# Windowed-attention transformer stacks with a chunked recurrent memory layer between them

A Trainium2 kernel in raw Bass, and a series of changes to it. Each change is traced through the code, then its result is given.

The kernel runs two stacks of six transformer layers on activations `x` kept in SBUF, and a memory module, processed in chunks of 16 steps, runs between the stacks. Each engine has its own program, and hand-counted semaphores order them; `Count` and `Chunk` turn layer, batch and chunk indices into the values to wait for. In a layer the sync queue loads weights through the two slots of `raw`, the scalar and vector engines split them into `wh` and `wl`, and the tensor engine projects, attends over windows and applies the feed-forward part through PSUM banks. In the memory module Pool prepares coefficients, the tensor and scalar engines form Gram matrices, the sync queue moves them to a batch-on-partitions layout, and the vector engine runs the recurrence. The vector engine also sets the constant columns of `xs`, `fs` and `v` at the start of each stack and counts them on `setup`.

## The inputs

The reference program's inputs, by name, type and shape:

~~~text
L0_attn_x: float32 [8, 256, 128]
L0_attn_norm_weight: float32 [128]
L0_attn_Wk: float32 [64, 128]
L0_attn_Wv: float32 [128, 128]
L0_attn_Wq: float32 [64, 128]
L0_attn_eta: float32 [64]
L0_attn_Wout: float32 [128, 128]
L0_ffn_Wqkv: float32 [6, 128, 3072]
L0_ffn_q_scale: float32 [6, 64]
L0_ffn_k_scale: float32 [6, 64]
L0_ffn_Wo: float32 [6, 1024, 128]
L0_ffn_ln_g: float32 [6, 128]
L0_ffn_ln_b: float32 [6, 128]
L0_ffn_W1: float32 [6, 128, 682]
L0_ffn_b1: float32 [6, 682]
L0_ffn_W2: float32 [6, 341, 128]
L0_ffn_b2: float32 [6, 128]
~~~

## The kernel

This version passes the check below. Parts that the changes do not touch are left out, as marked.

~~~python
from contextlib import ExitStack
import numpy as np
import concourse.bass as bass
from concourse import mybir
from concourse.alu_op_type import AluOpType as ALU
ACT = mybir.ActivationFunctionType
AX = mybir.AxisListType
F32 = mybir.dt.float32
F32R = mybir.dt.float32r
BF16 = mybir.dt.bfloat16
BATCH, SEQ, DIM = 8, 256, 128
LAYERS, HEADS, HEAD_DIM, WINDOW = 6, 16, 64, 32
INNER = HEADS * HEAD_DIM
PAIRS = HEADS // 2
UNITS = PAIRS // 2
FFN = int(DIM * 4 * 2 / 3)
CHUNKS = [(0, 128), (128, 128), (256, FFN - 256)]
TOKENS = BATCH * SEQ
WINDOWS = SEQ // WINDOW
PAD = WINDOW
VW = HEAD_DIM + 1
MASKED = -1e30
NORM_FLOOR = 1e-24
LN_SHIFT = 2.0 ** 20
SMALLS = 13
EPS = 1e-5
def tables():
# ... lines 28 to 49 left out
    mask = np.tile(mask.transpose(1, 0, 2)[:, :, None, :], (1, 1, 4, 1))
# ... lines 51 to 68 left out
MEM = 64
STEPS = 16
STEPS1 = STEPS + 1
MEM_SIZE = MEM * DIM
EPS_RMS, ETA_MIN = 1e-6, 1e-6
MEM_COLS = 2 * MEM + 2 * DIM + 2
GRAM = 2 * STEPS1 + STEPS
# ... lines 76 to 80 left out
CONST_COLS = MEAN0 + 128
class Count:
    def __init__(self, layer, stack):
        self.layer, self.stack = layer, stack
    def __call__(self, per, b, k):
        return self.layer * (per * BATCH) + (per * (BATCH * LAYERS * self.stack + b + 2) + k + 1)
    def x(self, b):
        return self.layer * BATCH + (BATCH * (LAYERS + 1) * self.stack + b + 1)
def build(nc, xT, w_qk, w_v, w_o, w_1, w_2, smalls, mem_w, consts, maskc, out, stacks=2, layers=LAYERS):
    x2 = nc.dram_tensor("x2", (DIM, TOKENS), F32, kind="Internal").ap()
    ctx = ExitStack()
    with ctx:
        def sb(name, shape, dt=F32):
            return ctx.enter_context(nc.sbuf_tensor(name, shape, dt))
        def ps(name, cols):
            return ctx.enter_context(nc.psum_tensor(name, [128, cols], F32))
        def sem(name):
            return ctx.enter_context(nc.semaphore(name))
# ... lines 99 to 118 left out
        def sb(name, shape, dt=F32):
            return ctx2.enter_context(nc.sbuf_tensor(name, shape, dt))
# ... lines 121 to 188 left out
        def chunk_buffers():
            alloc = ExitStack()
            def sb(name, shape):
                return alloc.enter_context(nc.sbuf_tensor(name, shape, F32))
# ... lines 193 to 216 left out
        NCH = SEQ // STEPS
# ... lines 218 to 228 left out
        ROOTS = 2 * STEPS
        ALL_X = BATCH * (layers + 1)
        class Chunk:
            def __init__(self, it, p):
                self.it, self.p = it, p
            def __call__(self, per, k, ahead=0):
                return self.it * (2 * per) + (per * (self.p + ahead + 2) + k + 1)
        def mid_sp(sp):
# ... lines 237 to 240 left out
            def gram(done):
                sp.wait_ge(gram_done, done(1, 0))
                for b in range(BATCH):
                    sp.dma_start(g.gram_b[b:b + 1, done.p, :, :], g.gram_s[:, GRAM * b:GRAM * b + GRAM]).then_inc(gram_in, 16)
            def start(done):
                sp.wait_ge(gp_done, done(2, 1))
                for b in range(BATCH):
                    sp.dma_start(g.gram_m[b:b + 1, :, 0:STEPS], g.gp_s[:, STEPS * b:STEPS * b + STEPS]).then_inc(start_in, 16)
                sp.dma_start(g.quad[:, 0:STEPS], g.hp_s[:, 0:BATCH * STEPS]).then_inc(start_in, 16)
                sp.dma_start(g.e_raw[:, :], g.hp_s[:, BATCH * STEPS:]).then_inc(start_in, 16)
            gram(Chunk(0, 0))
            with sp.Fori(0, NCH // 2) as it:
                for p in range(2):
                    start(Chunk(it, p))
                    d = Chunk(it, p)
                    sp.wait_ge(gram_done, d(1, 0, 1))
                    for b in range(BATCH):
                        sp.dma_start(g.gram_b[b:b + 1, 1 - p, :, :], g.gram_s[:, GRAM * b:GRAM * b + GRAM]).then_inc(gram_in, 16)
            sp.wait_ge(fin_dve, 8)
            sp.dma_start(x2, x[:, :]).then_inc(x2_out, 16)
            sp.wait_ge(x2_out, 16)
        def mid_pe(pe):
# ... lines 263 to 265 left out
            for c in range(4):
# ... lines 267 to 272 left out
                pe.wait_ge(mv, 8 * c + 4)
                pe.matmul(bank_r[0:64, :], wk_T, g.yn[:, cols], start=True, stop=True).then_inc(mp, 1)
                pe.matmul(bank_t[0:64, :], wq_T, g.yn[:, cols], start=True, stop=True).then_inc(mp, 1)
                pe.matmul(bank_m[:, :], wv_T, g.yn[:, cols], start=True, stop=True).then_inc(mp, 1)
            def prep(done, ahead):
                p = (done.p + ahead) % 2
                pe.wait_ge(prep_in, done(3, 2, ahead))
                pe.wait_ge(rows_done, done(2, 1, ahead - 1))
                for b in range(BATCH):
# ... lines 282 to 326 left out
            for c in range(4):
# ... lines 328 to 334 left out
                if c:
                    pe.wait_ge(fin_dve, 2 * c)
                pe.matmul(bank_r[:, :], wout_T, g.mem_T[:, :], start=True, stop=True).then_inc(fin_pe, 1)
        def mid_act(act):
            for s, per in ((rows_done, 2), (gram_done, 1), (gp_done, 2), (root_done, ROOTS)):
# ... lines 340 to 359 left out
            def prep_out(done, ahead, first=False):
                p = (done.p + ahead) % 2
                act.wait_ge(rows_full, done(2, 0, ahead))
                act.activation(g.v_rows[0:STEPS, p, :, :], bank_o[0:STEPS, :].rearrange("p (b f) -> p b f", b=BATCH), ACT.Copy)\
                    .then_inc(rows_done, 1)
                act.wait_ge(rows_full, done(2, 1, ahead))
                act.activation(g.ek_rows[0:STEPS, p, :, :], bank_t[0:STEPS, :].rearrange("p (b f) -> p b f", b=BATCH), ACT.Copy)\
                    .then_inc(rows_done, 1)
                act.wait_ge(gram_full, done(1, 0, ahead))
                if not first:
                    act.wait_ge(gram_in, 16 * BATCH * 1 + done.it * (2 * 16 * BATCH) + (16 * BATCH * (done.p + ahead - 1)))
                act.activation(g.gram_s[:, :], bank_m[0:STEPS1, 0:BATCH * GRAM], ACT.Copy).then_inc(gram_done, 1)
            act.wait_ge(mv, 32 + 16)
            prep_out(Chunk(0, 0), 0, True)
            with act.Fori(0, NCH // 2) as it:
                for p in range(2):
                    done = Chunk(it, p)
                    act.wait_ge(gp_full, done(1, 0))
                    act.wait_ge(start_in, it * (2 * 160) + 160 * p)
                    act.activation(g.gp_s[:, :], bank_r[0:STEPS1, 0:BATCH * STEPS], ACT.Copy).then_inc(gp_done, 1)
                    act.wait_ge(hp_full, done(1, 0))
                    act.activation(g.hp_s[:, :], bank_t[0:1, 0:2 * BATCH * STEPS], ACT.Copy).then_inc(gp_done, 1)
                    for i in range(STEPS):
                        act.wait_ge(want_root, done(ROOTS, 2 * i))
                        act.activation(g.w[:, i:i + 1], g.w2c[:, :], ACT.Sqrt).then_inc(root_done, 1)
                        act.wait_ge(want_root, done(ROOTS, 2 * i + 1))
                        act.activation(g.rt2[:, :], g.tau[:, :], ACT.Sqrt, scale=4.0).then_inc(root_done, 1)
                        if i == 4:
# ... lines 388 to 393 left out
        def mid_pool(pool):
# ... lines 395 to 398 left out
            PER = 12
            def prep(done, ahead, at, base):
                p = (done.p + ahead) % 2
                n = [0]
                def step(ins):
                    ins.then_inc(coef_step, 1)
                    n[0] += 1
                    pool.wait_ge(coef_step, base + n[0])
                pool.wait_ge(m_done, done(1, 0, ahead - 2))
                kc = g.kT[:, :, bass.ds(at, STEPS)]
                pool.tensor_copy(g.ke[:, p, :, 0:STEPS], kc).then_inc(prep_in, 1)
                pool.tensor_tensor(g.ke[:, p, :, STEPS:2 * STEPS], kc, g.eta[:, 0:1].unsqueeze(2).to_broadcast([MEM, BATCH, STEPS]),
                                   ALU.mult).then_inc(prep_in, 1)
                pool.wait_ge(prep_in, done(3, 1, ahead))
                pool.tensor_copy(g.vc[:, p, :, 0:STEPS], g.vT[:, :, bass.ds(at, STEPS)]).then_inc(prep_in, 1)
                pool.wait_ge(prep_in, done(3, 2, ahead))
                pool.wait_ge(gram_in, 16 * BATCH + done.it * (2 * 16 * BATCH) + 16 * BATCH * (done.p + ahead))
                gb = g.gram_b[:, p, :, :]
                kk, ee, vv = gb[:, 0:STEPS, 0:STEPS], gb[:, 0:STEPS, STEPS:2 * STEPS + 1], gb[:, 0:STEPS, 2 * STEPS + 1:]
                vdiag = gb.rearrange("b i m -> b (i m)")[:, 2 * STEPS + 1:2 * STEPS + 1 + (STEPS - 1) * (GRAM + 1) + 1:GRAM + 1]
                co = g.coef[:, p, :, :, :]
                full = [BATCH, STEPS, STEPS1, STEPS]
                step(pool.tensor_tensor(co[:, :, :, 0:STEPS], kk.unsqueeze(2).to_broadcast(full),
                                        vv.unsqueeze(3).to_broadcast(full), ALU.mult))
                step(pool.tensor_tensor(g.ab[:, :, :], ee, vv, ALU.mult))
                step(pool.tensor_tensor(co[:, :, :, STEPS], g.ab[:, :, :], g.cvec[:, :].unsqueeze(1).to_broadcast([BATCH, STEPS, STEPS1]),
                                        ALU.mult))
                step(pool.tensor_tensor(g.lin[:, p, :, 0:STEPS], kk, kk, ALU.add))
                step(pool.tensor_tensor(g.sqr[:, p, :, 0:STEPS], kk, kk, ALU.mult))
                step(pool.tensor_tensor(g.sqr[:, p, :, 0:STEPS], g.sqr[:, p, :, 0:STEPS],
                                        vdiag.unsqueeze(2).to_broadcast([BATCH, STEPS, STEPS]), ALU.mult))
                abdiag = g.ab[:, :, :].rearrange("b i l -> b (i l)")[:, 0:(STEPS - 1) * (STEPS1 + 1) + 1:STEPS1 + 1]
                step(pool.tensor_tensor(g.sqr[:, p, :, STEPS], abdiag, g.cvec[:, STEPS:].to_broadcast([BATCH, STEPS]), ALU.mult))
                step(pool.tensor_tensor(g.kap2[:, p, :], gb[:, STEPS, 0:STEPS], gb[:, STEPS, 0:STEPS], ALU.add))
                pool.tensor_tensor(g.sigh[:, p, :], gb[:, 0:STEPS, GRAM - 1], g.half[:, :].to_broadcast([BATCH, STEPS]), ALU.mult).then_inc(coef_done, 1)
                pool.wait_ge(coef_done, done(1, 0, ahead))
                return n[0]
# ... lines 436 to 439 left out
        def mid_dve(dve):
            for s, per in ((want_root, ROOTS), (yt_done, 1), (ysq_done, 2), (cf_done, 2), (scaled_done2, 1), (m_done, 1)):
                dve.sem_inc(s, 2 * per)
            for c in range(4):
# ... lines 444 to 461 left out
                for r, (bank, dst) in enumerate(((bank_r, g.kT), (bank_t, g.qT))):
                    dve.wait_ge(ma, 9 * c + 7 + r)
                    dve.scalar_tensor_tensor(out=dst[:, 2 * c:2 * c + 2, 0:SEQ], in0=bank[0:64, :].rearrange("p (b t) -> p b t", b=2),
                                             scalar=0.0, in1=g.neg[:, r, :].rearrange("p (b t) -> p b t", b=2),
                                             op0=ALU.max, op1=ALU.add).then_inc(mv, 1)
            dve.wait_ge(ma, 36)
            dve.scalar_tensor_tensor(out=g.eta[:, :], in0=eta_in, scalar=-1.0, in1=eta_in, op0=ALU.mult, op1=ALU.max).then_inc(mv, 1)
            dve.wait_ge(mv, 32 + 1)
            dve.tensor_scalar(g.eta[:, :], g.eta[:, :], ETA_MIN, None, ALU.max).then_inc(mv, 1)
            dve.memset(g.kT[:, :, SEQ:], 0.0).then_inc(mv, 1)
            dve.memset(g.vT[:, :, SEQ:], 0.0).then_inc(mv, 1)
            dve.memset(g.ke[:, :, :, 2 * STEPS:], 1.0).then_inc(mv, 1)
            dve.memset(g.vc[:, :, :, STEPS:], 1.0).then_inc(mv, 1)
            dve.memset(g.ek_rows[:, :, :, :], 1.0).then_inc(mv, 1)
            dve.memset(g.v_rows[:, :, :, :], 1.0).then_inc(mv, 1)
            dve.memset(g.lin[:, :, :, STEPS:], 1.0).then_inc(mv, 1)
            dve.memset(g.cvec[:, 0:STEPS], 2.0 / MEM_SIZE).then_inc(mv, 1)
            dve.memset(g.cvec[:, STEPS:], 1.0 / MEM_SIZE).then_inc(mv, 1)
# ... lines 480 to 485 left out
            def chunk(done, base):
                p, n = done.p, [0]
                def step(ins, wait=True):
                    ins.then_inc(dve_step, 1)
                    n[0] += 1
                    if wait:
                        dve.wait_ge(dve_step, base + n[0])
                def stt(out, in0, scalar, in1, op0, op1):
                    return dve.scalar_tensor_tensor(out=out, in0=in0, scalar=scalar, in1=in1, op0=op0, op1=op1)
                dve.wait_ge(y_full, done(1, 0))
                dve.tensor_copy(g.yt[:, :, :], bank_c[:, 0:2 * STEPS * BATCH].rearrange("p (b j) -> p b j", b=BATCH)).then_inc(yt_done, 1)
                dve.wait_ge(yt_done, done(1, 0))
                dve.tensor_tensor(g.ysq[:, 0, :, :], g.yt[:, :, 0:STEPS], g.yt[:, :, 0:STEPS], ALU.mult).then_inc(ysq_done, 1)
                dve.tensor_tensor(g.ysq[:, 1, :, :], g.yt[:, :, STEPS:], g.vc[:, p, :, 0:STEPS], ALU.mult).then_inc(ysq_done, 1)
                step(stt(g.quad[:, STEPS:], g.nd[:, :], -1.0, g.itau[:, :], ALU.mult, ALU.mult))
                step(dve.memset(g.gram_m[:, STEPS, STEPS:], 0.0), False)
                step(dve.memset(g.tau[:, :], 1.0), False)
                step(dve.memset(g.rt2[:, :], 2.0), False)
                dve.wait_ge(start_in, done.it * (2 * 160) + 160 * (p + 1))
                step(dve.tensor_scalar(g.gram_m[:, 0:STEPS, STEPS], g.e_raw[:, :], 2.0 / MEM_SIZE, None, ALU.mult))
                dve.wait_ge(coef_done, done(1, 0))
                mean = g.gram_m[:, STEPS, STEPS:]
                for i in range(STEPS):
                    now, nxt_ = slice(i, i + 1), slice(i + 1, STEPS1)
                    step(dve.tensor_tensor(g.lv[:, :], g.lin[:, p, i, :], g.gram_m[:, i, :], ALU.mult), False)
                    step(dve.tensor_tensor(g.u2[:, :], mean, g.kap2[:, p, now], ALU.mult))
                    step(stt(g.pn[:, :], g.sigh[:, p, now], g.u2[:, :], g.gram_m[:, i, now], ALU.mult, ALU.subtract), False)
                    step(stt(g.s1[:, :], g.u2[:, :], float(DIM // 4), g.gram_m[:, STEPS, now], ALU.mult, ALU.subtract))
# ... lines 514 to 517 left out
                    step(stt(g.w2_[:, :], g.pn[:, :], g.rt2[:, :], g.s3[:, :], ALU.mult, ALU.add))
                    dve.tensor_scalar(g.w2c[:, :], g.w2_[:, :], 0.0, None, ALU.max).then_inc(want_root, 1)
                    dve.wait_ge(root_done, done(ROOTS, 2 * i))
                    w = g.w[:, now]
# ... lines 522 to 550 left out
            for c in range(4):
                cols = slice(512 * c, 512 * c + 512)
                dve.wait_ge(fin_pe, 2 * c + 2)
                dve.tensor_tensor(x[:, cols], x[:, cols], bank_r[:, :], ALU.add).then_inc(fin_dve, 1)
                dve.wait_ge(fin_dve, 2 * c + 1)
                dve.tensor_tensor(x[:, cols], x[:, cols], g.x1[:, cols], ALU.add).then_inc(fin_dve, 1)
        NCONV = 4
        block = ctx.enter_context(nc.Block())
        def layer_of(layer, stack):
            return layer + LAYERS * stack
        @block.sync
        def _(sp):
            sp.dma_start(x[:, :], xT).then_inc(x_in, 16)
            sp.dma_start(memw[:, :], mem_w).then_inc(memw_in, 16)
            sp.dma_start(const[:, :], consts).then_inc(const_in, 16)
            sp.dma_start(maskf[:, :], maskc).then_inc(const_in, 16)
            for stack in range(stacks):
                if stack:
                    mid_sp(sp)
                with sp.Fori(0, layers) as layer:
                    done = Count(layer, stack)
                    nth = layer_of(layer, stack)
                    for c in range(NCONV):
                        sp.wait_ge(wl_done, nth * NCONV + max(0, c - 1))
                        sp.dma_start(raw[:, c % 2, :], w_qk[layer, :, c * INNER:(c + 1) * INNER]).then_inc(raw_in[c % 2], 16)
                        if c == 1:
                            sp.wait_ge(v_full, done(8, -1, 7))
                            sp.dma_start(wv[:, :], w_v[layer]).then_inc(wv_in, 16)
                            sp.wait_ge(x_ready, done.x(7))
                            sp.dma_start(small[:, :], smalls[layer]).then_inc(small_in, 16)
                    sp.dma_start(wo[:, :, :], w_o[layer].rearrange("(c p) n -> p c n", p=128)).then_inc(wo_in, 16)
                    sp.dma_start(w1[:, :], w_1[layer]).then_inc(w1_in, 16)
                    sp.dma_start(w2[:, 0:2, :], w_2[layer, 0:256, :].rearrange("(c p) n -> p c n", p=128)).then_inc(w1_in, 16)
                    sp.dma_start(w2[0:FFN - 256, 2, :], w_2[layer, 256:FFN, :]).then_inc(w1_in, 16)
            for c in range(4):
                cols = slice(512 * c, 512 * c + 512)
                if c:
                    sp.wait_ge(end_dve, c)
                sp.dma_start(xo[:, :], (x2 if stacks > 1 else xT)[:, cols]).then_inc(xo_in, 16)
            for c in range(4):
                cols = slice(512 * c, 512 * c + 512)
# ... lines 592 to 595 left out
        def _(pe):
# ... lines 597 to 599 left out
            pe.wait_ge(const_in, 32)
            pe.wait_ge(setup, 5)
            def project(done, b, u, kind, which, bank, full):
                p = b % 2
                n = 2 * u + kind
                if kind == 0:
                    if which == 0:
                        pe.wait_ge(rq_done, done(4, b, u - 1))
                    else:
                        pe.wait_ge(kn_done, done(4, b, u - 1))
                else:
                    pe.wait_ge(prod_done, done(16, b, 4 * u + which))
                    if which == 0:
                        pe.wait_ge(sq_done, done(8, b, 2 * u))
                sec = 2 * kind + which
                for a in range(2):
                    w = slice(sec * INNER + (2 * u + a) * 128, sec * INNER + (2 * u + a + 1) * 128)
                    dst = bank[:, a * SEQ:(a + 1) * SEQ]
                    pe.matmul(dst, wh[:, w], xh[:, p, :], start=True, stop=False)
                    pe.matmul(dst, wl[:, w], xh[:, p, :], start=False, stop=False)
                    last = pe.matmul(dst, wh[:, w], xl[:, p, :], start=False, stop=True)
                last.then_inc(full, 1)
            def values(done, b, w, before):
                p = b % 2
                before()
                for e in range(2):
                    last = pe.matmul(bank_m[64 * e:64 * e + 64, :], xs[:, p, w * WINDOW:w * WINDOW + 64],
                                     wv[:, :].rearrange("p (c e d) -> p e c d", e=2, d=HEAD_DIM)[:, e, :, :],
                                     start=True, stop=True)
                last.then_inc(v_full, 1)
            def norms(done, b, u):
                pe.wait_ge(sq_done, done(8, b, 2 * u + 1))
                pe.wait_ge(prod_done, done(16, b, 4 * u + 2))
                for a in range(2):
                    for kind in range(2):
                        last = pe.matmul(bank_c[32 * kind:32 * kind + 32, 0:SEQ], head_sum[:, a, :], sq[:, kind, a, :],
                                         start=(a == 0), stop=(a == 1))
                last.then_inc(nsum_full, 1)
            def spread_norms(done, b, u):
                pe.wait_ge(rnorm_done, done(4, b, u))
                pe.wait_ge(prod_done, done(16, b, 4 * u + 3))
                for a in range(2):
                    last = pe.matmul(bank_r[:, a * SEQ:(a + 1) * SEQ], spread[32:64, a, :], rnorm[32:64, :],
                                     start=True, stop=True)
                last.then_inc(spread_full, 1)
                for j in range(2):
                    last = pe.transpose(bank_c[:, SEQ + 32 * j:SEQ + 32 * j + 32], rnorm[0:32, 128 * j:128 * j + 128],
                                        ident[0:32, 0:32])
                last.then_inc(rqt_full, 1)
            def scores(done, b, i):
                p, j, oct_ = b % 2, i // 2, i % 2
                half = 256 * (i % 2)
                pe.wait_ge(kn_done, done(4, b, 2 * oct_ + 1))
                pe.wait_ge(qadd_done, done(4, b, 2 * oct_ + 1))
                pe.wait_ge(diff_done, done(4, b, i - 2))
# ... lines 655 to 668 left out
                last.then_inc(s_full, 1)
            def probs_T(done, b, i):
                pe.wait_ge(prob_done, done(4, b, i))
                pe.wait_ge(ot_done, done(4, b, i - 1))
                for c in range(4):
                    last = pe.transpose(bank_t[:, 128 * c:128 * c + 128], prob[:, i % 2, 128 * c:128 * c + 128], ident)
                last.then_inc(pt_full, 1)
            def attend(done, b, i):
                p, j, oct_ = b % 2, i // 2, i % 2
                pe.wait_ge(setup, 5)
                pe.wait_ge(pt_done, done(4, b, i))
                pe.wait_ge(v_done, done(8, b, 4 * j + 3))
                pe.wait_ge(o_done, done(4, b, i - 1))
                for c in range(4):
                    for g in range(4):
                        for e in range(2):
                            rows = slice(64 * e, 64 * e + 64)
                            last = pe.matmul(bank_o[32 * g:32 * g + 32, 512 * e + VW * c:512 * e + VW * c + VW],
                                             probT[rows, i % 2, 128 * c + 32 * g:128 * c + 32 * g + 32],
                                             v[rows, p, 4 * j + g, 4 * oct_ + c, :], start=True, stop=True)
                last.then_inc(o_full, 1)
            def out_T(done, b, i):
                pe.wait_ge(o_done, done(4, b, i))
                pe.wait_ge(pt_done, done(4, b, i))
                for c in range(4):
                    last = pe.transpose(bank_t[:, 128 * c:128 * c + 128], o[:, i % 2, 128 * c:128 * c + 128], ident)
                last.then_inc(ot_full, 1)
# ... lines 696 to 718 left out
            for stack in range(stacks):
# ... lines 720 to 727 left out
                                pe.wait_ge(fin_dve, 8)
                            else:
                                pe.wait_ge(x_in, 16)
                            src = x[:, c * 512:c * 512 + 512]
                        else:
                            pe.wait_ge(pro_act, (stack * 4 + c) * 3 + 1)
                            src = sq[:, 0, :, :].rearrange("p a t -> p (a t)")
                        pe.matmul(bank_c[:, :], mean_w, src, start=True, stop=True).then_inc(pro_pe, 1)
                pe.wait_ge(pro_dve, (stack * 4 + 4) * 2)
                pe.wait_ge(setup, 5 + 3 * stack)
                with pe.Fori(0, layers) as layer:
                    done = Count(layer, stack)
                    nth = layer_of(layer, stack)
                    used = {"m": None}
                    def m_free():
                        if used["m"] is None:
                            pe.wait_ge(x_ready, done.x(7))
                        else:
                            pe.wait_ge(*used["m"])
                    def V(b, w):
                        values(done, b, w, m_free)
                        used["m"] = (v_done, done(8, b, w))
                    def F(b, step):
                        ffn(done, b, step, m_free)
                        used["m"] = [(x1_done, done(1, b, 0)), (fc_done, done(1, b, 0)), (fl_done, done(1, b, 0)),
                                     (hid_done, done(3, b, 0)), (hid_done, done(3, b, 1)), (hid_done, done(3, b, 2)),
                                     (x_ready, done.x(b + BATCH))][step]
                    for b in range(-1, BATCH + 1):
# ... lines 756 to 758 left out
                        for i in range(4):
# ... lines 760 to 764 left out
                                out_T(done, b, i - 1)
                            elif i == 0 and prev is not None:
                                out_T(done, prev, 3)
                            if nxt is not None:
                                if i == 0:
                                    pe.wait_ge(xl_done, done(1, nxt, 0))
                                    if nxt == 0:
                                        pe.wait_ge(wv_in, nth * 16 + 16)
                                if nxt == 0:
                                    pe.wait_ge(wl_done, nth * NCONV + (2 if i == 0 else 4))
                                project(done, nxt, i, 0, 0, bank_c, c_full)
                                project(done, nxt, i, 0, 1, bank_r, r_full)
                                V(nxt, 2 * i)
                                if nxt == 0:
                                    pe.wait_ge(wl_done, nth * NCONV + 4)
                                project(done, nxt, i, 1, 0, bank_c, c_full)
                                project(done, nxt, i, 1, 1, bank_r, r_full)
                                V(nxt, 2 * i + 1)
                                norms(done, nxt, i)
                            if att:
                                probs_T(done, b, i)
                            if prev is not None:
                                if i == 0:
                                    if prev == 0:
                                        pe.wait_ge(wo_in, nth * 16 + 16)
                                        pe.wait_ge(w1_in, nth * 48 + 48)
                                F(prev, [0, 2, 4, 6][i])
                            if nxt is not None:
# ... lines 793 to 796 left out
        def _(act):
# ... lines 798 to 802 left out
            for stack in range(stacks):
# ... lines 804 to 814 left out
                with act.Fori(0, layers) as layer:
                    done = Count(layer, stack)
                    nth = layer_of(layer, stack)
                    def to_xh(b):
                        act.wait_ge(xs_done, done(2, b, 1))
                        act.wait_ge(r_full, done(8, b - 2, 7))
                        act.activation(xh[:, b % 2, :], xs[:, b % 2, PAD:], ACT.Copy).then_inc(xh_done, 1)
                    def square(b, u, kind):
                        act.wait_ge(c_full, done(8, b, 2 * u + kind))
                        if kind == 0:
                            act.wait_ge(nsum_full, done(4, b, u - 1))
                        act.activation(sq[:, kind, :, :], bank_c[:, :].rearrange("p (a t) -> p a t", a=2), ACT.Square)\
                            .then_inc(sq_done, 1)
                    def values_out(b, w):
                        act.wait_ge(v_full, done(8, b, w))
                        act.wait_ge(o_full, done(4, b - 2, 3))
                        act.activation(v[:, b % 2, w, :, 0:HEAD_DIM], bank_m[:, :].rearrange("p (c d) -> p c d", d=HEAD_DIM),
                                       ACT.Copy).then_inc(v_done, 1)
                    def rnorms(b, u):
                        act.wait_ge(clamp_done, done(4, b, u))
                        act.activation(nlog[:, :], nsum[:, :], ACT.Ln).then_inc(log_done, 1)
                        act.wait_ge(log_done, done(4, b, u))
                        act.wait_ge(rqt_full, done(4, b, u - 1))
                        act.activation(rnorm[:, :], nlog[:, :], ACT.Exp, bias=norm_bias, scale=-0.5).then_inc(rnorm_done, 1)
                    def exps(b, i):
                        act.wait_ge(scaled_done, done(4, b, i))
                        act.wait_ge(pt_full, done(4, b, i - 2))
                        act.activation(prob[:, i % 2, :], diff[:, i % 2, :], ACT.Exp).then_inc(prob_done, 1)
                    def probs_out(b, i):
                        act.wait_ge(pt_full, done(4, b, i))
                        act.wait_ge(o_full, done(4, b, i - 2))
                        act.activation(probT[:, i % 2, :], bank_t[:, :], ACT.Copy).then_inc(pt_done, 1)
                    def out_out(b, i):
                        act.wait_ge(ot_full, done(4, b, i))
                        act.wait_ge(f_full, done(7, b - 1, 0))
                        j, oct_ = i // 2, i % 2
                        act.activation(oT[:, 4 * oct_:4 * oct_ + 4, 128 * j:128 * j + 128],
                                       bank_t[:, :].rearrange("p (c t) -> p c t", c=4), ACT.Copy).then_inc(ot_done, 1)
                    def gelu(b, c):
                        n = CHUNKS[c][1]
                        act.wait_ge(f_full, done(7, b, 3 + c))
                        act.wait_ge(hid_done, done(3, b, c - 1))
                        act.activation(gl[0:n, :], bank_m[0:n, SEQ:2 * SEQ], ACT.Gelu, bias=small[0:n, 10 + c:11 + c])\
                            .then_inc(gelu_done, 1)
                    def fvar(b):
                        act.wait_ge(f_full, done(7, b, 2))
                        act.activation(fl[:, :], bank_m[:, 0:SEQ], ACT.Ln, bias=eps).then_inc(fl_done, 1)
                        act.wait_ge(fl_done, done(1, b, 0))
                        act.wait_ge(fm_done, done(1, b - 1, 0))
                        act.activation(fr[:, :], fl[:, :], ACT.Exp, scale=-0.5).then_inc(fr_done, 1)
                    act.preload_act_table_set("natural_log_exp_and_others")
                    act.wait_ge(r_full, done(8, -1, 7))
                    for c in range(NCONV):
                        act.wait_ge(raw_in[c % 2], nth * 32 + 16 * (c // 2 + 1))
                        act.activation(wh[:, c * INNER:(c + 1) * INNER], raw[:, c % 2, :], ACT.Copy).then_inc(wh_done, 1)
                        if c == 0:
# ... lines 871 to 903 left out
                                    act.preload_act_table_set("natural_log_exp_and_others")
                            if i == 1 and b + 2 < BATCH:
                                to_xh(b + 2)
        @block.vector
        def _(dve):
            for s, per in ((prod_done, 16), (clamp_done, 4), (rq_done, 4), (kn_done, 4), (max_done, 4), (diff_done, 4),
                           (rsum_done, 4), (o_done, 4), (xl_done, 1), (x1_done, 1), (fs_done, 2), (fc_done, 1),
                           (fm_done, 1), (fn_done, 1), (hid_done, 3), (xs_done, 2)):
                dve.sem_inc(s, 2 * per)
            dve.wait_ge(const_in, 32)
            dve.tensor_copy(identb[:, :], ident).then_inc(setup, 1)
            dve.tensor_copy(mask[:, :, :], maskf[:, :].rearrange("p (f n) -> p f n", f=2)).then_inc(setup, 1)
            dve.wait_ge(setup, 2)
            for stack in range(stacks):
                if stack:
                    mid_dve(dve)
                    dve.wait_ge(coef_done, NCH + 3)
                    dve.wait_ge(rows_done, 2 * (NCH + 3))
                    dve.wait_ge(gram_done, NCH + 3)
                    dve.wait_ge(gram_in, 16 * BATCH * (NCH + 1))
                    dve.wait_ge(fin_act, 4)
                dve.memset(xs[:, :, 0:PAD + 1], 0.0).then_inc(setup, 1)
                dve.memset(fs[:, 0:1], 0.0).then_inc(setup, 1)
                dve.memset(v[:, :, :, :, HEAD_DIM:VW], 1.0).then_inc(setup, 1)
                dve.wait_ge(setup, 5 + 3 * stack)
                for c in range(TOKENS // 512):
                    at = stack * 4 + c
                    xc = x[:, c * 512:c * 512 + 512]
                    dve.wait_ge(pro_pe, at * 2 + 1)
                    if c == 0:
                        dve.wait_ge(*((x2_out, 16) if stack else (x_in, 16)))
                    dve.tensor_tensor(xc, xc, bank_c[:, :], ALU.subtract).then_inc(pro_dve, 1)
                    dve.wait_ge(pro_act, at * 3 + 3)
# ... lines 937 to 940 left out
                with dve.Fori(0, layers) as layer:
                    done = Count(layer, stack)
                    nth = layer_of(layer, stack)
                    def shift_tokens(b):
                        dve.wait_ge(x_ready, done.x(b))
                        dve.wait_ge(v_full, done(8, b - 2, 7))
                        dve.wait_ge(xl_done, done(1, b - 2, 0))
                        p = b % 2
                        dve.tensor_copy(xs[0:64, p, PAD:], x[0:64, SEQ * b:SEQ * b + SEQ]).then_inc(xs_done, 1)
                        dve.tensor_copy(xs[64:128, p, PAD + 1:], x[64:128, SEQ * b:SEQ * b + SEQ - 1]).then_inc(xs_done, 1)
                    def to_xl(b):
                        dve.wait_ge(xh_done, done(1, b, 0))
                        dve.tensor_tensor(xl[:, b % 2, :], xs[:, b % 2, PAD:], xh[:, b % 2, :].bitcast(F32), ALU.subtract)\
                            .then_inc(xl_done, 1)
                    def product(b, u, kind, which):
                        bank, full = ((bank_c, c_full), (bank_r, r_full))[which]
                        dve.wait_ge(full, done(8, b, 2 * u + kind))
                        if which == 0:
                            dve.wait_ge(sq_done, done(8, b, 2 * u + kind))
                            dve.wait_ge((qadd_done, kadd_done)[kind], done(4, b, u - 1))
                        table = rots[:, 2 * kind + which, :].unsqueeze(1).to_broadcast([128, 2, SEQ])
                        dve.tensor_tensor(prod[:, 2 * kind + which, :, :], bank[:, :].rearrange("p (a t) -> p a t", a=2),
                                          table, ALU.mult).then_inc(prod_done, 1)
                    def clamp(b, u):
                        dve.wait_ge(nsum_full, done(4, b, u))
                        dve.wait_ge(log_done, done(4, b, u - 1))
                        dve.tensor_scalar(nsum[:, :], bank_c[0:64, 0:SEQ], NORM_FLOOR, LN_SHIFT, ALU.max, ALU.mult)\
                            .then_inc(clamp_done, 1)
                    def norms_out(b, u):
                        dve.wait_ge(spread_full, done(4, b, u))
                        dve.wait_ge(kadd_done, done(4, b, u))
                        ku = k[:, b % 2, 2 * u:2 * u + 2, :]
                        dve.tensor_tensor(ku, ku, bank_r[:, :].rearrange("p (a t) -> p a t", a=2), ALU.mult)\
                            .then_inc(kn_done, 1)
                        dve.wait_ge(rqt_full, done(4, b, u))
                        if u == 0:
                            dve.wait_ge(scaled_done, done(4, b - 2, 3))
                        dve.tensor_copy(rq[:, b % 2, :, 4 * u:4 * u + 4],
                                        bank_c[:, SEQ:SEQ + 64].rearrange("p (j h) -> p j h", j=2)[:, :, 0:4])\
                            .then_inc(rq_done, 1)
                    def shift_scores(b, i):
                        half = 256 * (i % 2)
                        s4 = bank_s[:, :].rearrange("p (e n) -> p e n", e=2)[:, :, half:half + 256]\
                            .rearrange("p e (c k) -> p e c k", c=4)
                        m = smax[:, i % 2, :].rearrange("p (e c) -> p e c", e=2)
                        dve.wait_ge(s_full, done(4, b, i))
                        dve.tensor_reduce(m, s4, AX.X, ALU.max).then_inc(max_done, 1)
                        dve.wait_ge(max_done, done(4, b, i))
                        dve.wait_ge(prob_done, done(4, b, i - 2))
                        d = diff[:, i % 2, :].rearrange("p (c e k) -> p e c k", c=4, e=2)
# ... lines 991 to 994 left out
                    def out_norm(b, i):
# ... lines 996 to 999 left out
                        dve.wait_ge(o_done, done(4, b, i - 1))
                        dve.reciprocal(r, o4[:, :, :, HEAD_DIM]).then_inc(rsum_done, 1)
                        dve.wait_ge(rsum_done, done(4, b, i))
                        dve.wait_ge(ot_full, done(4, b, i - 2))
# ... lines 1004 to 1008 left out
                    def ffn(b, step):
                        xb = x[:, SEQ * b:SEQ * b + SEQ]
                        dve.wait_ge(f_full, done(7, b, step))
                        if step == 0:
                            dve.tensor_tensor(xb, xb, bank_m[:, 0:SEQ], ALU.add).then_inc(x1_done, 1)
                            dve.wait_ge(x1_done, done(1, b, 0))
                            dve.tensor_copy(fs[0:64, :], xb[0:64, :]).then_inc(fs_done, 1)
                            dve.tensor_copy(fs[64:128, 1:], xb[64:128, 0:SEQ - 1]).then_inc(fs_done, 1)
                        elif step == 1:
                            dve.wait_ge(fs_done, done(2, b, 1))
                            dve.tensor_tensor(fc[:, :], fs[:, :], bank_m[:, 0:SEQ], ALU.subtract).then_inc(fc_done, 1)
                        elif step == 2:
                            dve.wait_ge(fr_done, done(1, b, 0))
# ... lines 1022 to 1025 left out
                        elif step < 6:
                            c, n = step - 3, CHUNKS[step - 3][1]
                            dve.wait_ge(gelu_done, done(3, b, c))
                            dve.scalar_tensor_tensor(out=hid[0:n, c, :], in0=bank_m[0:n, 0:SEQ], scalar=small[0:n, 7 + c:8 + c],
                                                     in1=gl[0:n, :], op0=ALU.add, op1=ALU.mult).then_inc(hid_done, 1)
                        else:
                            dve.scalar_tensor_tensor(out=xb, in0=bank_m[:, 0:SEQ], scalar=small[:, 6:7], in1=xb,
                                                     op0=ALU.add, op1=ALU.add).then_inc(x_ready, 1)
                    shift_tokens(0)
                    dve.wait_ge(small_in, nth * 16 + 16)
                    for t in range(4):
                        dve.tensor_scalar(rots[:, t, :], rot[:, t, :], small[:, t:t + 1], None, ALU.mult).then_inc(rots_done, 1)
                    for c in range(NCONV):
                        dve.wait_ge(wh_done, nth * NCONV + c + 1)
                        sec = slice(c * INNER, (c + 1) * INNER)
                        dve.tensor_tensor(wl[:, sec], raw[:, c % 2, :], wh[:, sec].bitcast(F32), ALU.subtract)\
                            .then_inc(wl_done, 1)
                        if c == 0:
                            to_xl(0)
                    dve.wait_ge(rots_done, nth * 4 + 4)
                    for b in range(-1, BATCH + 1):
                        nxt = b + 1 if b + 1 < BATCH else None
# ... lines 1048 to 1085 left out
                    def scale_scores(b, i):
                        pool.wait_ge(diff_done, done(4, b, i))
                        if i < 2:
                            pool.wait_ge(rq_done, done(4, b, 3))
                        d = diff[:, i % 2, :].rearrange("p (h k) -> p h k", k=64)
                        r = rq[:, b % 2, i // 2, 8 * (i % 2):8 * (i % 2) + 8].unsqueeze(2).to_broadcast([128, 8, 64])
                        pool.tensor_tensor(d, d, r, ALU.mult).then_inc(scaled_done, 1)
                    def rotate(b, u, kind):
                        pool.wait_ge(prod_done, done(16, b, 4 * u + 2 * kind + 1))
                        pool.wait_ge(s_full, done(4, b - 2, 3))
                        dst = (q, k)[kind][:, b % 2, 2 * u:2 * u + 2, :]
                        pool.tensor_tensor(dst, prod[:, 2 * kind, :, :], prod[:, 2 * kind + 1, :, :], ALU.add)\
                            .then_inc((qadd_done, kadd_done)[kind], 1)
# ... lines 1099 to 1110 left out
    def swapped(w, axis):
        parts = np.split(w, w.shape[axis] // half, axis)
        return np.concatenate([parts[i ^ 1] for i in range(len(parts))], axis)
# ... lines 1114 to 1133 left out
def kernel(**inputs):
# ... lines 1135 to 1138 left out
    for name, a in layout(inputs).items():
        a = np.ascontiguousarray(a)
        arrays[f"in_{name}"] = a
        args.append(nc.dram_tensor(f"in_{name}", a.shape, mybir.dt.from_np(a.dtype), kind="ExternalInput").ap())
    args.append(nc.dram_tensor("out", (DIM, TOKENS), F32, kind="ExternalOutput").ap())
# ... lines 1144 to 1147 left out
~~~

## The check

Each version is built for the chip and then run in the instruction-level simulator with its race detector on. The run must end, and the outputs must be finite and agree with the reference within bounds. A version can fail by a data race (a PSUM bank conflict among them), a semaphore race, a deadlock, NaN or inf, wrong values, a read of memory that it has not written, or a refusal by the build. The simulator fills memory that was never written with NaN and refuses most reads of bytes that still belong to an earlier tile.

## Change 1, to the kernel above

~~~diff
--- before.py
+++ after.py
@@ -407,8 +407,7 @@
                 pool.wait_ge(m_done, done(1, 0, ahead - 2))
                 kc = g.kT[:, :, bass.ds(at, STEPS)]
                 pool.tensor_copy(g.ke[:, p, :, 0:STEPS], kc).then_inc(prep_in, 1)
-                pool.tensor_tensor(g.ke[:, p, :, STEPS:2 * STEPS], kc, g.eta[:, 0:1].unsqueeze(2).to_broadcast([MEM, BATCH, STEPS]),
-                                   ALU.mult).then_inc(prep_in, 1)
+                pool.tensor_scalar(g.ke[:, p, :, STEPS:2 * STEPS], kc, g.eta[:, 0:1], None, ALU.mult).then_inc(prep_in, 1)
                 pool.wait_ge(prep_in, done(3, 1, ahead))
                 pool.tensor_copy(g.vc[:, p, :, 0:STEPS], g.vT[:, :, bass.ds(at, STEPS)]).then_inc(prep_in, 1)
                 pool.wait_ge(prep_in, done(3, 2, ahead))
@@ -423,7 +422,7 @@
                 step(pool.tensor_tensor(g.ab[:, :, :], ee, vv, ALU.mult))
                 step(pool.tensor_tensor(co[:, :, :, STEPS], g.ab[:, :, :], g.cvec[:, :].unsqueeze(1).to_broadcast([BATCH, STEPS, STEPS1]),
                                         ALU.mult))
-                step(pool.tensor_tensor(g.lin[:, p, :, 0:STEPS], kk, kk, ALU.add))
+                step(pool.tensor_scalar(g.lin[:, p, :, 0:STEPS], kk, 2.0, None, ALU.mult))
                 step(pool.tensor_tensor(g.sqr[:, p, :, 0:STEPS], kk, kk, ALU.mult))
                 step(pool.tensor_tensor(g.sqr[:, p, :, 0:STEPS], g.sqr[:, p, :, 0:STEPS],
                                         vdiag.unsqueeze(2).to_broadcast([BATCH, STEPS, STEPS]), ALU.mult))
~~~

Two `pool.tensor_tensor` calls in `prep` become `pool.tensor_scalar`: the second half of `g.ke` is scaled by `g.eta[:, 0:1]` as a per-partition scalar, and `g.lin` becomes `kk` times 2.0. Two things are to be checked: whether each new call writes the same elements with the same values as the old one, and whether the counts on `prep_in` and `coef_step` still match their waits.

`kc` is `g.kT[:, :, bass.ds(at, STEPS)]`, 64 partitions of 8 × 16 elements, and the output `g.ke[:, p, :, STEPS:2 * STEPS]` has the same shape. The old call broadcast `g.eta[:, 0:1]` over those 128 elements of each partition. The new one passes the same [64, 1] column as a scalar, one value per partition, so each element is the same fp32 product. The read of `g.eta` stays at the same point of the Pool program and crosses no wait. `kk` is 8 partitions of 16 × 16; `kk` times 2.0 and `kk` plus `kk` are the same exact doubling, written to the same `g.lin[:, p, :, 0:STEPS]`.

The new `g.ke` call carries one `.then_inc(prep_in, 1)`. `done(3, 1, ahead)` still counts two calls of the chunk and `done(3, 2, ahead)` three. The `g.lin` call stays inside `step`, the fourth of eight, so `coef_step` rises by eight per chunk and `n[0]` returns 8. Pool waits on that step before the `g.sigh` call raises `coef_done`, after which the vector engine reads `g.lin`.

Verdict: it passes the check.

Result: the version passed the check.

## Change 2, to the kernel above

~~~diff
--- before.py
+++ after.py
@@ -249,6 +249,7 @@
                 sp.dma_start(g.quad[:, 0:STEPS], g.hp_s[:, 0:BATCH * STEPS]).then_inc(start_in, 16)
                 sp.dma_start(g.e_raw[:, :], g.hp_s[:, BATCH * STEPS:]).then_inc(start_in, 16)
             gram(Chunk(0, 0))
+            sp.sem_inc(start_in, 1)
             with sp.Fori(0, NCH // 2) as it:
                 for p in range(2):
                     start(Chunk(it, p))
@@ -375,7 +376,7 @@
                 for p in range(2):
                     done = Chunk(it, p)
                     act.wait_ge(gp_full, done(1, 0))
-                    act.wait_ge(start_in, it * (2 * 160) + 160 * p)
+                    act.wait_ge(start_in, it * (2 * 160) + 160 * p + 1)
                     act.activation(g.gp_s[:, :], bank_r[0:STEPS1, 0:BATCH * STEPS], ACT.Copy).then_inc(gp_done, 1)
                     act.wait_ge(hp_full, done(1, 0))
                     act.activation(g.hp_s[:, :], bank_t[0:1, 0:2 * BATCH * STEPS], ACT.Copy).then_inc(gp_done, 1)
@@ -501,7 +502,7 @@
                 step(dve.memset(g.gram_m[:, STEPS, STEPS:], 0.0), False)
                 step(dve.memset(g.tau[:, :], 1.0), False)
                 step(dve.memset(g.rt2[:, :], 2.0), False)
-                dve.wait_ge(start_in, done.it * (2 * 160) + 160 * (p + 1))
+                dve.wait_ge(start_in, done.it * (2 * 160) + 160 * (p + 1) + 1)
                 step(dve.tensor_scalar(g.gram_m[:, 0:STEPS, STEPS], g.e_raw[:, :], 2.0 / MEM_SIZE, None, ALU.mult))
                 dve.wait_ge(coef_done, done(1, 0))
                 mean = g.gram_m[:, STEPS, STEPS:]
@@ -571,7 +572,7 @@
                     done = Count(layer, stack)
                     nth = layer_of(layer, stack)
                     for c in range(NCONV):
-                        sp.wait_ge(wl_done, nth * NCONV + max(0, c - 1))
+                        sp.wait_ge(wl_done, nth * NCONV + max(0, c - 1) + 1)
                         sp.dma_start(raw[:, c % 2, :], w_qk[layer, :, c * INNER:(c + 1) * INNER]).then_inc(raw_in[c % 2], 16)
                         if c == 1:
                             sp.wait_ge(v_full, done(8, -1, 7))
@@ -771,12 +772,12 @@
                                     if nxt == 0:
                                         pe.wait_ge(wv_in, nth * 16 + 16)
                                 if nxt == 0:
-                                    pe.wait_ge(wl_done, nth * NCONV + (2 if i == 0 else 4))
+                                    pe.wait_ge(wl_done, nth * NCONV + (2 if i == 0 else 4) + 1)
                                 project(done, nxt, i, 0, 0, bank_c, c_full)
                                 project(done, nxt, i, 0, 1, bank_r, r_full)
                                 V(nxt, 2 * i)
                                 if nxt == 0:
-                                    pe.wait_ge(wl_done, nth * NCONV + 4)
+                                    pe.wait_ge(wl_done, nth * NCONV + 4 + 1)
                                 project(done, nxt, i, 1, 0, bank_c, c_full)
                                 project(done, nxt, i, 1, 1, bank_r, r_full)
                                 V(nxt, 2 * i + 1)
@@ -910,6 +911,7 @@
                            (rsum_done, 4), (o_done, 4), (xl_done, 1), (x1_done, 1), (fs_done, 2), (fc_done, 1),
                            (fm_done, 1), (fn_done, 1), (hid_done, 3), (xs_done, 2)):
                 dve.sem_inc(s, 2 * per)
+            dve.sem_inc(wl_done, 1)
             dve.wait_ge(const_in, 32)
             dve.tensor_copy(identb[:, :], ident).then_inc(setup, 1)
             dve.tensor_copy(mask[:, :, :], maskf[:, :].rearrange("p (f n) -> p f n", f=2)).then_inc(setup, 1)
~~~

The change adds one increment to `start_in` in `mid_sp` and one to `wl_done` in the vector block, and raises the shown waits on both semaphores by one. Two things are to be checked: whether every wait on `start_in` and `wl_done` still stands for the same completed work, and whether the first raised wait on each semaphore can be met by an increment that does not depend on it.

`start` issues eight transfers into `g.gram_m`, one into `g.quad` and one into `g.e_raw`: 10 × 16 = 160 per chunk. With one count added first, n landed chunks leave 160n + 1. The scalar wait asks exactly that, and the vector wait `160 * (p + 1) + 1` adds the whole current chunk. A later `start` cannot fill in, because its `gp_done` count is raised after that scalar wait. `wl_done` gains four per layer plus the one seed. The raised waits therefore still stand for `max(0, c - 1)` subtractions on the sync queue, and for two or four before `project`.

The scalar engine's first raised wait asks for 1. The sync queue adds it after `gram(Chunk(0, 0))`, which needs `gram_done` at 3, and `prep_out(Chunk(0, 0), 0, True)` supplies that before the scalar loop.

On `wl_done` the sync queue first asks for 1, and `dve.sem_inc(wl_done, 1)` precedes `dve.wait_ge(const_in, 32)`. Loads 0 and 1 ask for 1, loads 2 and 3 for 2 and 3. Subtractions then bring the counts 3 and 5 without any `project`.

Verdict: it passes the check.

Result: the version passed the check.

## Change 3, to the kernel above

~~~diff
--- before.py
+++ after.py
@@ -675,7 +675,6 @@
                 last.then_inc(pt_full, 1)
             def attend(done, b, i):
                 p, j, oct_ = b % 2, i // 2, i % 2
-                pe.wait_ge(setup, 5)
                 pe.wait_ge(pt_done, done(4, b, i))
                 pe.wait_ge(v_done, done(8, b, 4 * j + 3))
                 pe.wait_ge(o_done, done(4, b, i - 1))
@@ -734,7 +733,6 @@
                             src = sq[:, 0, :, :].rearrange("p a t -> p (a t)")
                         pe.matmul(bank_c[:, :], mean_w, src, start=True, stop=True).then_inc(pro_pe, 1)
                 pe.wait_ge(pro_dve, (stack * 4 + 4) * 2)
-                pe.wait_ge(setup, 5 + 3 * stack)
                 with pe.Fori(0, layers) as layer:
                     done = Count(layer, stack)
                     nth = layer_of(layer, stack)
~~~

The change removes two tensor-engine waits on `setup`, one at the head of `attend` and one before the layer loop of each stack. Two things are to be checked: whether the memset of the last column of `v` is still ordered before the `attend` matmuls in each stack, and whether the memset of the `xs` padding is still ordered before the `values` matmuls through the wait on `pro_dve`.

`setup` counts two `tensor_copy` calls and three memsets per stack, all on the vector engine. The tensor block keeps its early `pe.wait_ge(setup, 5)`, which needs both copies and all three memsets of stack 0, so `v[:, :, :, :, HEAD_DIM:VW]` is set before any `attend` there. In stack 1 the vector engine itself passes `dve.wait_ge(setup, 5 + 3 * stack)`, which is 8, only after that stack's three memsets have completed. Its prologue increments of `pro_dve` come after that wait. The tensor engine's `pe.wait_ge(pro_dve, (stack * 4 + 4) * 2)` asks for 16 before the layer loop, where every `attend` lies. The removed wait in `attend` asked only for 5, a count already held.

`values` reads `xs[:, p, w * WINDOW:w * WINDOW + 64]`, so window 0 takes the padding columns 0 to 31. It too runs only inside the layer loop. The chain is memset of `xs`, vector wait on `setup` at 5 or 8, `pro_dve` increments, tensor wait for 8 or 16, then `values`. Each link is a retained line in each stack.

Verdict: it passes the check.

Result: the version passed the check.

## Change 4, to the kernel above

~~~diff
--- before.py
+++ after.py
@@ -249,6 +249,7 @@
                 sp.dma_start(g.quad[:, 0:STEPS], g.hp_s[:, 0:BATCH * STEPS]).then_inc(start_in, 16)
                 sp.dma_start(g.e_raw[:, :], g.hp_s[:, BATCH * STEPS:]).then_inc(start_in, 16)
             gram(Chunk(0, 0))
+            sp.sem_inc(start_in, 1)
             with sp.Fori(0, NCH // 2) as it:
                 for p in range(2):
                     start(Chunk(it, p))
~~~

The change adds one increment of `start_in` on the sync queue after `gram(Chunk(0, 0))` and leaves every wait on that semaphore as it was. Two things are to be checked: whether the vector engine's wait on `start_in` still implies that all of a chunk's `start` transfers have landed, and whether the scalar engine's wait still implies that `g.gp_s` and `g.hp_s` have been read before it overwrites them.

One `start` call issues eight transfers into `g.gram_m`, one into `g.quad` and one into `g.e_raw`, each adding 16, or 160 in all. The new `sp.sem_inc(start_in, 1)` runs before the first of them, so chunk 0 ends at 161. The vector engine still waits for `done.it * (2 * 160) + 160 * (p + 1)`, which is 160 there. The Trainium skill's DMA page says that each engine a transfer uses posts its own +1 once its data has landed, and that only the full count means all landed. Here 1 + 159 meets the wait with one engine's share still in flight. The next lines read `g.e_raw` and the `g.gram_m` rows those transfers write, so the wait can pass part-way.

The scalar engine's wait is 0 in chunk 0 and 160 in chunk 1, where the same 159 lets it overwrite `g.gp_s` under an unfinished read. That fault comes second. Before chunk 1 the scalar engine needs `want_root` increments of chunk 0, and the vector engine issues those only after its own `start_in` wait.

Verdict: it fails with a semaphore race.

Result: the version failed with a semaphore race.

~~~text
SemaphoreRace: DVE (I-15913) waits for semaphore $183 start_in >= 160, which can be met part-way through SP (I-144) (incremented it to 1), SP (I-155) (incremented it to 17), SP (I-156) (incremented it to 33), SP (I-157) (incremented it to 49), SP (I-158) (incremented it to 65), SP (I-159) (incremented it to 81), SP (I-160) (incremented it to 97), SP (I-161) (incremented it to 113), SP (I-162) (incremented it to 129), SP (I-163) (incremented it to 145), SP (I-164) (incremented it to 161): on hardware the wait may pass before all of it has landed.
~~~

## Change 5, to the kernel above

~~~diff
--- before.py
+++ after.py
@@ -910,6 +910,7 @@
                            (rsum_done, 4), (o_done, 4), (xl_done, 1), (x1_done, 1), (fs_done, 2), (fc_done, 1),
                            (fm_done, 1), (fn_done, 1), (hid_done, 3), (xs_done, 2)):
                 dve.sem_inc(s, 2 * per)
+            dve.sem_inc(wl_done, 1)
             dve.wait_ge(const_in, 32)
             dve.tensor_copy(identb[:, :], ident).then_inc(setup, 1)
             dve.tensor_copy(mask[:, :, :], maskf[:, :].rearrange("p (f n) -> p f n", f=2)).then_inc(setup, 1)
~~~

The change adds one increment of `wl_done` at the start of the vector block and leaves the waits on that semaphore as they were. Two things are to be checked: whether the sync queue's wait on `wl_done` still implies that the subtraction has read `raw[:, c % 2, :]` before it is reloaded, and whether the tensor engine's waits still imply that the `wl` sections read by `project` are written.

In layer 0 of stack 0 the sync queue's waits on `wl_done` are 0, 0, 1 and 2 for `c` from 0 to 3. Load 2 goes into `raw[:, 0, :]`, the slot of load 0. The count 1 used to come from subtraction 0, which waits for `wh_done` and so for the scalar copy of that slot into `wh`. Now `dve.sem_inc(wl_done, 1)` supplies it at block start. The other waits ahead of load 2 are `v_full` at 16 and `x_ready` at 8, the counts just before this layer's first `values` and `ffn` results; neither stands for a read of `raw`. Load 2 may therefore write the slot while `act.activation(wh[:, c * INNER:(c + 1) * INNER], raw[:, c % 2, :], ACT.Copy)` has yet to read load 0. That is an unordered write against a read.

The tensor engine's count of 2 now stands for one subtraction, so `project` could read `wl` section 1 unwritten. This is met later: it needs subtraction 0, which stands behind `dve.wait_ge(small_in, nth * 16 + 16)`, while load 2 is issued straight after the `small` transfer.

Verdict: it fails with a data race.

Result: the version failed with a data race.

~~~text
RaceCondition: Single-core race (core 0)
WRITE(raw) without proper synchronization with prior op READ(raw) which is Activation instruction #13, but this WRITE is only synchronized with Activation instructions through #12. The current op is SDMA packets on HWDGE queue of SP (qSPDynamicHW) engines 0,1,2,3,4,5,6,7,8,9,10,11,12,13,14,15 (#8 on engine 0).
Prior Instruction I-10818 : ACT Activation wait:S[raw_in0]>=R[Activation_tmp_10815] out=[dt.float32r@wh_set:[[4096, 128], [1, 1024]]] in=[dt.float32@raw_set:[[2048, 128], [1, 1024]], 0, 1, 0] func=ActivationFunctionType.Copy  update:S[wh_done]++1
[cut]
~~~

## Change 6, to the kernel above

~~~diff
--- before.py
+++ after.py
@@ -913,7 +913,10 @@
             dve.wait_ge(const_in, 32)
             dve.tensor_copy(identb[:, :], ident).then_inc(setup, 1)
             dve.tensor_copy(mask[:, :, :], maskf[:, :].rearrange("p (f n) -> p f n", f=2)).then_inc(setup, 1)
-            dve.wait_ge(setup, 2)
+            dve.memset(xs[:, :, 0:PAD + 1], 0.0).then_inc(setup, 1)
+            dve.memset(fs[:, 0:1], 0.0).then_inc(setup, 1)
+            dve.memset(v[:, :, :, :, HEAD_DIM:VW], 1.0).then_inc(setup, 1)
+            dve.wait_ge(setup, 5)
             for stack in range(stacks):
                 if stack:
                     mid_dve(dve)
~~~

The change adds three memsets, of `xs`, `fs` and `v`, before the stack loop, each incrementing `setup`, and raises the wait there from 2 to 5; the memsets inside the loop stay. Two things are to be checked: whether `5 + 3 * stack` still implies that the loop's memsets in that stack have finished, and whether readers of `xs`, `fs` and `v` are ordered after those memsets.

`setup` now reaches 5 before the stack loop: two copies and three memsets, all covered by `dve.wait_ge(setup, 5)`. The loop's memsets bring it to 8 in stack 0 and 11 in stack 1. The waits for `5 + 3 * stack` are 5 and 8, counts held before that stack's own memsets run. They no longer cover the loop's memsets, so the readers must be ordered by something else.

After its early wait for 5 the tensor engine's prologue reads `x`, `sq` and `mean_w`, none of the three buffers. `values` and `attend` lie in the layer loop, behind `pe.wait_ge(pro_dve, (stack * 4 + 4) * 2)`, 8 and then 16. The stack's `pro_dve` increments sit on vector instructions placed after the loop's memsets. The Trainium skill's PSUM page gives VectorE a strict FIFO queue and says that attached updates fire on completion.

`to_xh` waits for `xs_done`, raised by `shift_tokens` later on that same queue. The `fc` subtraction reads `fs` on that queue after `fs_done`. Both sets of memsets write the same constants, 0.0 and 1.0.

Verdict: it passes the check.

Result: the version passed the check.

## Change 7, on top of change 2

~~~diff
--- before.py
+++ after.py
@@ -911,7 +911,6 @@
                            (rsum_done, 4), (o_done, 4), (xl_done, 1), (x1_done, 1), (fs_done, 2), (fc_done, 1),
                            (fm_done, 1), (fn_done, 1), (hid_done, 3), (xs_done, 2)):
                 dve.sem_inc(s, 2 * per)
-            dve.sem_inc(wl_done, 1)
             dve.wait_ge(const_in, 32)
             dve.tensor_copy(identb[:, :], ident).then_inc(setup, 1)
             dve.tensor_copy(mask[:, :, :], maskf[:, :].rearrange("p (f n) -> p f n", f=2)).then_inc(setup, 1)
~~~

The change removes the vector block's initial `dve.sem_inc(wl_done, 1)` and leaves the waits on `wl_done` with their added one. Two things are to be checked: whether the sync queue's first wait on `wl_done` can be met before any `raw` load has been issued, and whether each tensor-engine wait before `project` asks for a count that the vector engine can reach without waiting on that `project`.

With `nth` and `c` both 0, the sync queue's wait is 0 × 4 + `max(0, c - 1)` + 1, which is 1, and it stands before the first `raw` transfer. In the version it starts from, the seed supplied that count. Now the only printed increments of `wl_done` are the subtractions, so it is 0.

Subtraction 0 waits for `wh_done` at 1. The scalar copy that raises it waits for `raw_in[0]` at 16, and only the `raw` transfer behind the sync queue's wait adds that. The vector engine stops even earlier, at `dve.wait_ge(small_in, nth * 16 + 16)`: 0 against 16, and the `small` transfer is issued at `c == 1` on the same blocked queue. Sync waits for vector, and vector waits for sync.

The tensor engine's waits ask for 3 and 5. Three subtractions need no `project`, but layer 0 holds only four. The fifth belongs to layer 1, which the vector engine reaches after a batch loop that waits for `c_full` from `project`. That is a second circle, and the sync queue's stop at its first layer load comes before it.

Verdict: it deadlocks.

Result: the version deadlocked.

~~~text
DeadlockException: Deadlock detected!
simulate(): machine quiescent with 10 timeline(s) still parked — deadlock:
  Core 0: SP waits for DVE, DVE waits for SP.
  The program has branches, so an instruction said to be still to come may never run.
  Core 0: SP is stuck at I-20397 (FusedRegOps, just before kernel.py:576): wl_done (Sem141) is 0 and must be >= 1. DVE I-14065 (TensorTensor, kernel.py:1042) would add 1, but comes 5 instructions after I-14056, where DVE is stuck; 7 more instructions would add to it.
  Core 0: DVE is stuck at I-14056 (TensorScalarPtr, kernel.py:1038): small_in (Sem151) is 0 and must be >= 16. SP I-96 (DMACopy, kernel.py:581) would add 16, but comes 9 instructions after I-20397, where SP is stuck; 1 more instruction would add to it.
[cut]
~~~
